# A change to a kernel

A Trainium2 kernel in raw Bass. Each change is traced through the code before it is run; then its result is given, and at the end why.

## The inputs

The reference program's inputs, by name, type and shape:

~~~text
x: float32 [64, 32, 128]
ctx_1024: float32 [64, 257, 128]
L0_xattn_Wv: float32 [128, 128]
L0_xattn_Wk: float32 [128, 128]
L0_xattn_Wq: float32 [128, 128]
L0_xattn_Wo: float32 [128, 128]
L0_xattn_bo: float32 [128]
L0_attn_W_dkv: float32 [128, 32]
L0_attn_W_uk: float32 [32, 512]
L0_attn_W_uv: float32 [32, 512]
L0_attn_W_dq: float32 [128, 64]
L0_attn_W_uq: float32 [64, 512]
L0_attn_W_qr: float32 [64, 256]
L0_attn_W_kr: float32 [128, 32]
L0_attn_W_out: float32 [512, 128]
L0_attn_idx_wq: float32 [128, 256]
L0_attn_idx_wk: float32 [128, 64]
L0_attn_idx_w: float32 [4]
L0_attn_raw_delta: float32 [16]
L0_ffn_w_router: float32 [8, 128]
L0_ffn_w_gate: float32 [8, 352, 128]
L0_ffn_w_up: float32 [8, 352, 128]
L0_ffn_w_down: float32 [8, 128, 352]
~~~

## The kernel

This version passes the check below. Parts that the changes do not touch are left out, as marked.

~~~python
import concourse.bass as bass
from concourse import mybir
from contextlib import ExitStack
import math
F32 = mybir.dt.float32
F32R = mybir.dt.float32r
ALU = mybir.AluOpType
ACT = mybir.ActivationFunctionType
AX = mybir.AxisListType
# ... lines 10 to 15 stand in the diff
T = B * L // 128
NH, DH, DR = 8, 64, 32
CKV, CQ = 32, 64
E, I = 8, 352
TB = 4
U = E * I // 128
PARTS = 3
# ... lines 23 to 30 left out
def bc(ap, shape):
    return ap.broadcast_to(shape)
def f(ap):
    return ap.bitcast(F32)
def counts(value):
    return not isinstance(value, int) or value > 0
def build(nc, x, ctxT, wq, wk, wv, wo, bo, w_dq, w_kv, w_uqT, w_ukT, w_uvT, w_qr, w_out, raw_delta,
          w_router, w_gate, w_up, w_down, ident, head_mask, cos_pos, sin_pos, own_sequence, expert_rank, expert_sel, out):
    held = ExitStack()
    with held:
        def sb(name, shape, dt=F32, stack=held):
            return stack.enter_context(nc.sbuf_tensor(name, shape, dt))
        def sem(name):
            return held.enter_context(nc.semaphore(name))
        X = sb("X", [128, T, D])
        I128 = sb("I128", [128, 128])
# ... lines 47 to 55 left out
        Wvo = sb("Wvo", [128, 2, D])
        cosT = sb("cosT", [128, 16])
        sinT = sb("sinT", [128, 16])
        BM = sb("BM", [128, 4])
        wrT = sb("wrT", [128, E])
        rank = sb("rank", [128, E])
        SELr = sb("SELr", [32, Q, 128], F32R)
        GW = sb("GW", [128, U, 128])
        UW = sb("UW", [128, U, 128])
        DW = sb("DW", [128, U, D])
        GH, GL = sb("GH", [128, U, 128], F32R), sb("GL", [128, U, 128], F32R)
        UH, UL = sb("UH", [128, U, 128], F32R), sb("UL", [128, U, 128], F32R)
        WH, WL = sb("WH", [128, U, D], F32R), sb("WL", [128, U, D], F32R)
# ... lines 69 to 94 stand in the diff
        cpos, spos = sb("cpos", [128, 16], F32, first), sb("spos", [128, 16], F32, first)
        uqT = sb("uqT", [DH, NH, CQ], F32, first)
        ukT = sb("ukT", [DH, NH, CKV], F32, first)
        uvT = sb("uvT", [DH, NH, CKV], F32, first)
        woutS = PT[0:DH, 0:2, :].rearrange("p a n -> p (a n)").rearrange("p (h d) -> p h d", h=NH)
        first.close()
        OUT = sb("OUT", [128, 4, D])
# ... lines 102 to 137 left out
        YS = sb("YS", [128, 512])
        PS = held.enter_context(nc.psum_tensor("PS", [128, 8, 512], F32))
        bank = [PS[:, i, :] for i in range(8)]
        in_x = [sem(f"in_x{n}") for n in range(4)]
        in_ident, in_sa, in_wqk, in_attn, in_moe, in_rot = (sem("in_" + n) for n in ("ident", "sa", "wqk", "attn", "moe", "rot"))
        in_ctx = [sem(f"in_ctx{j}") for j in range(4)]
# ... lines 144 to 162 stand in the diff
            "os", "o", "x2", "pe_ready", "kr", "ckv", "blocks")}
        c = {n: sem("c_" + n) for n in (
            "xe", "turned", "xeT", "xeH", "xeL", "logits", "tk", "pair", "comb", "combT", "ct", "cbm", "cb",
# ... lines 166 to 171 stand in the diff
            return 2 * i + s - 1
        LN_STEPS = 8
        def finish_norm(v, n):
            done = [LN_STEPS * n]
            def step(ins):
                ins.then_inc(ln_step, 1)
                done[0] += 1
                return done[0]
            half, dif, dev = lnt[:, 0, :], lnt[:, 1, :], lnt[:, 2, :]
            step(v.tensor_tensor(half, ST[:, :, 1], ST[:, :, 4], ALU.add))
            step(v.tensor_tensor(dif, ST[:, :, 1], ST[:, :, 4], ALU.subtract))
            n3 = step(v.tensor_tensor(dev, ST[:, :, 2], ST[:, :, 5], ALU.add))
            v.wait_ge(ln_step, n3)
            step(v.tensor_scalar(mean[:, :], half, 0.5, None, ALU.mult))
            step(v.scalar_tensor_tensor(out=lnt[:, 3, :], in0=dif, scalar=0.25, in1=dif, op0=ALU.mult, op1=ALU.mult))
            n6 = step(v.tensor_scalar(var[:, :], dev, 1.0 / D, EPS, ALU.mult, ALU.add))
            v.wait_ge(ln_step, n6)
            step(v.tensor_tensor(var[:, :], var[:, :], lnt[:, 3, :], ALU.add))
            v.wait_ge(std_ready, n + 1)
            n8 = step(v.reciprocal(rstd[:, :], std[:, :]))
# ... lines 192 to 197 left out
        def _(sp):
            sp.dma_start(small[:, 0, :], bc(raw_delta.unsqueeze(0), [128, 16])).then_inc(in_rot, 16)
            for dst, src in ((cpos, cos_pos), (spos, sin_pos), (BM, own_sequence)):
                sp.dma_start(dst[:, :], src).then_inc(in_rot, 16)
            for n in range(4):
                sp.dma_start(X[:, 4 * n:4 * n + 4, :], x[512 * n:512 * n + 512, :].rearrange("(t p) d -> p t d", p=128)).then_inc(in_x[n], 16)
            sp.dma_start(I128[:, :], ident).then_inc(in_ident, 16)
            for dst, src in ((WqS, wq), (WkS, wk), (WvS, wv), (WoS, wo), (HM, head_mask)):
                sp.dma_start(dst[:, :], src).then_inc(in_wqk, 16)
# ... lines 207 to 214 stand in the diff
                sp.dma_start(dst, src).then_inc(in_attn, 16)
            sp.dma_start(WA[:, :, 1, :], w_qr).then_inc(wqr_in, 16)
            sp.dma_start(WkvS[:, :], w_kv).then_inc(in_attn, 16)
            sp.dma_start(WdqS[:, :], w_dq).then_inc(in_attn, 16)
            for j in range(4):
                load_ctx(4 + j, j)
            sp.dma_start(GW[:, :, :], w_gate).then_inc(in_moe, 16)
            sp.dma_start(UW[:, :, :], w_up).then_inc(in_moe, 16)
            sp.dma_start(DW[:, :, :], w_down).then_inc(in_moe, 16)
            sp.dma_start(wrT[:, :], w_router).then_inc(in_moe, 16)
            sp.dma_start(rank[:, :], expert_rank).then_inc(in_moe, 16)
            with sp.Fori(2, T) as i:
                for j in range(4):
                    load_ctx(4 * i + j, j)
            sp.wait_ge(x1_stats, 2 * T)
            sp.dma_start(SEL[:, :, :], expert_sel).then_inc(in_sel, 16)
            sp.sem_inc(out_free, 1)
            with sp.Fori(0, TB) as tb:
                sp.wait_ge(c["out"], 4 * tb + 4)
                sp.dma_start(out[bass.ds(tb * 512, 512), :].rearrange("(t p) d -> p t d", p=128), OUT[:, :, :]).then_inc(stored, 16)
                sp.wait_ge(stored, 16 * tb + 16)
# ... lines 236 to 288 stand in the diff
                for s in range(2):
                    w = first_of(i, s)
                    g.wait_ge(b["ckv"], w)
                    if counts(w - 2):
                        g.wait_ge(b["pv"], w - 2)
                    g.tensor_tensor(CKB[:, s, :, :], bc(TT[:, s, 8, 0, :].unsqueeze(1), [128, 4, 32]),
                                    bc(BM[:, :].unsqueeze(2), [128, 4, 32]), ALU.mult).then_inc(b["blocks"], 1)
                for s in range(2):
                    w = first_of(i, s)
                    g.wait_ge(b["sp"], w)
                    full = [128, 9, 2, 16]
                    g.tensor_tensor(MS[:, s, :, :, :], SPL[:, s, :, :, :], bc(sinT[:, :].unsqueeze(1).unsqueeze(1), full), ALU.mult).then_inc(b["ms"], 1)
            def split_part(e, n, hi, lo, w):
                g.tensor_copy(hi, w).then_inc(c["w_hi"], 1)
                g.wait_ge(c["w_hi"], PARTS * e + n)
                g.tensor_tensor(lo, w, f(hi), ALU.subtract).then_inc(c["w_lo"], 1)
            def split_expert(e):
                for n, (w, hi, lo) in enumerate(((GW, GH, GL), (UW, UH, UL), (DW, WH, WL))):
                    at = bass.ds(I * e, I)
                    flat = lambda ap: ap[:, :, :].rearrange("p u d -> p (u d)")[:, at]
                    split_part(e, n + 1, flat(hi), flat(lo), flat(w))
            g.wait_ge(in_rot, 64)
# ... lines 311 to 313 left out
            with g.Fori(1, PAIRS) as i:
                first_stage(i)
                split_expert(i)
            def weighted(tb, n):
# ... lines 318 to 321 left out
                if counts(at - 1):
                    g.wait_ge(c["hL"], at - 1)
                g.tensor_tensor(hc[:, n % 2, :], hu[:, n % 2, :], CB[:, q % 2, :], ALU.mult).then_inc(c["hc"], 1)
# ... lines 325 to 328 left out
            with g.Fori(1, TB) as tb:
                for n in range(U):
                    weighted(tb, n)
        @block.scalar
        def _(a):
            a.wait_ge(in_rot, 64)
            a.activation(small[:, 1, :], small[:, 0, :], ACT.Exp, scale=-1.0).then_inc(rot_act, 1)
            a.wait_ge(rot_step, 5)
# ... lines 337 to 344 stand in the diff
                a.activation(XLT[:, 512 * n:512 * n + 512], bank[n][:, :], ACT.Copy).then_inc(ln_copied, 1)
            def scale_queries(n):
                a.wait_ge(q_ready, n + 1)
                a.activation(XL[:, 4 * n:4 * n + 4, :].rearrange("p t d -> p (t d)"), bank[n][:, :], ACT.Copy,
                             scale=XD ** -0.5).then_inc(q_scaled, 1)
            normed_out(0)
            for n in range(1, 4):
# ... lines 352 to 397 stand in the diff
                for j in range(4):
# ... lines 399 to 405 stand in the diff
                    a.wait_ge(b["turned"], first_of(i, s))
                    a.activation(xlT[:, s, :], bank[s][:, 0:128], ACT.Copy).then_inc(b["xlT"], 1)
            def softmax_exp(i):
                for s in range(2):
                    a.wait_ge(b["sub"], second_of(i, s))
                    a.activation(SE[:, s, :, :], SD[:, s, :, :], ACT.Exp, scale=(DH + DR) ** -0.5).then_inc(b["se"], 1)
            def softplus_exp(i):
                for s in range(2):
# ... lines 414 to 416 left out
                    a.activation(RR[:, s, 0:8, :], q[:, :, 1, :], ACT.Copy).then_inc(b["rr"], 1)
# ... lines 418 to 421 left out
                    a.activation(EX[:, s, :, :], AB[:, s, :, :], ACT.Exp, scale=-1.0).then_inc(b["exp"], 1)
            def softplus_log(i):
                for s in range(2):
                    w = first_of(i, s)
                    a.wait_ge(b["exp"], w)
                    a.activation(LG[:, s, :, :], EX[:, s, :, :], ACT.Ln, bias=1.0).then_inc(b["ln"], 1)
                for s in range(2):
                    q = bank[2 + s][:, :].rearrange("p (h c d) -> p h c d", c=2, d=32)
                    a.activation(TT[:, s, 0:8, 0, :], q[:, :, 0, :], ACT.Copy).then_inc(b["copied"], 1)
            def rotated(i):
                for s in range(2):
                    a.wait_ge(b["T"], first_of(i, s))
                    a.activation(XT[:, s, 0:4, :].rearrange("p a n -> p (a n)"), bank[2 + s][:, :], ACT.Copy).then_inc(b["xt_a"], 1)
            def step(i, before=True, after=True):
                if before:
                    softmax_exp(i)
                softplus_exp(i)
                if after:
                    normed_turned(i + 1)
                softplus_log(i)
                rotated(i)
            normed_turned(0)
            step(0, before=False)
            with a.Fori(1, PAIRS - 1) as i:
                step(i)
            step(PAIRS - 1, after=False)
            softmax_exp(PAIRS)
            root(a, 2)
            def whole(n):
                a.wait_ge(c["turned"], n + 1)
                a.activation(xeT[:, 512 * n:512 * n + 512], bank[n][:, :], ACT.Copy).then_inc(c["xeT"], 1)
            def upper(n):
                a.activation(xeH[:, 512 * n:512 * n + 512], bank[n][:, :], ACT.Copy).then_inc(c["xeH"], 1)
# ... lines 455 to 486 left out
            def block_of(tb, first=False):
                for n in range(U):
# ... lines 489 to 493 left out
                    if first and n in (1, 2):
                        for m in (2 * n - 2, 2 * n - 1):
                            a.wait_ge(c["combT"], m + 1)
                            a.activation(CT[:, 512 * m:512 * m + 512], bank[4 + m % 2][0:32, :], ACT.Copy).then_inc(c["ct"], 1)
# ... lines 498 to 502 left out
            with a.Fori(1, TB) as tb:
# ... lines 504 to 508 left out
        def _(v):
            v.wait_ge(in_rot, 64)
            v.wait_ge(rot_act, 1)
            sm = lambda n: small[:, n, :]
            v.tensor_scalar(sm(1), sm(1), 1.0, None, ALU.add).then_inc(rot_step, 1)
# ... lines 514 to 516 left out
            v.tensor_scalar(sm(2), sm(2), -math.pi, math.pi / 2, ALU.mult, ALU.add).then_inc(rot_step, 1)
            v.wait_ge(rot_step, 3)
            v.scalar_tensor_tensor(out=sm(4), in0=sm(2), scalar=-1.0, in1=sm(2), op0=ALU.mult, op1=ALU.max).then_inc(rot_step, 1)
            v.wait_ge(rot_step, 4)
            v.tensor_scalar(sm(4), sm(4), -1.0, math.pi / 2, ALU.mult, ALU.add).then_inc(rot_step, 1)
            v.wait_ge(rot_act, 3)
            v.scalar_tensor_tensor(out=sm(1), in0=sm(3), scalar=-2.0, in1=sm(5), op0=ALU.mult, op1=ALU.mult).then_inc(rot_step, 1)
            v.scalar_tensor_tensor(out=sm(2), in0=sm(3), scalar=2.0, in1=sm(3), op0=ALU.mult, op1=ALU.mult).then_inc(rot_step, 1)
            v.wait_ge(rot_step, 7)
            v.tensor_scalar(sm(2), sm(2), 1.0, None, ALU.subtract).then_inc(rot_step, 1)
            v.wait_ge(rot_step, 8)
            v.tensor_tensor(cosT[:, :], cpos[:, :], sm(2), ALU.mult).then_inc(rot_step, 1)
            v.tensor_tensor(sm(0), spos[:, :], sm(1), ALU.mult).then_inc(rot_step, 1)
            v.tensor_tensor(sinT[:, :], spos[:, :], sm(2), ALU.mult).then_inc(rot_step, 1)
            v.tensor_tensor(sm(3), cpos[:, :], sm(1), ALU.mult).then_inc(rot_step, 1)
            v.wait_ge(rot_step, 12)
            v.tensor_tensor(cosT[:, :], cosT[:, :], sm(0), ALU.subtract).then_inc(rot_step, 1)
            v.tensor_tensor(sinT[:, :], sinT[:, :], sm(3), ALU.add).then_inc(rot_step, 1)
            for t in range(T):
                if t % 4 == 0:
                    v.wait_ge(in_x[t // 4], 16)
                v.bn_stats(ST[:, t, :], X[:, t, :]).then_inc(x1_stats, 1)
            v.wait_ge(x1_stats, T)
# ... lines 540 to 615 stand in the diff
            with v.Fori(1, T - 1) as i:
                for j in range(4):
# ... lines 618 to 624 stand in the diff
            def normed_tiles(i):
                for s in range(2):
                    t = 2 * i + s
                    v.tensor_scalar(xl[:, s, :], X[:, bass.ds(t, 1), :].rearrange("p t d -> p (t d)"),
                                    mean[:, bass.ds(t, 1)], rstd[:, bass.ds(t, 1)], ALU.subtract, ALU.mult).then_inc(b["xl"], 1)
            def centred_scores(i):
                for s in range(2):
# ... lines 632 to 636 left out
                    v.tensor_reduce(nm8[:, s, :], SS[:, s, :, :], AX.X, ALU.max).then_inc(b["max"], 1)
                    v.wait_ge(b["max"], w)
                    v.tensor_tensor(SD[:, s, :, :], SS[:, s, :, :], bc(nm8[:, s, :].unsqueeze(2), [128, 8, 32]), ALU.subtract).then_inc(b["sub"], 1)
# ... lines 640 to 643 left out
            def keys_and_values(i):
                for s in range(2):
                    v.tensor_copy(RR[:, s, 8, :], bank[s][:, 256 + CKV:256 + CKV + DR]).then_inc(b["kr"], 1)
                    v.tensor_copy(TT[:, s, 8:10, 0, :], bc(bank[s][:, 256:256 + CKV].unsqueeze(1), [128, 2, 32])).then_inc(b["ckv"], 1)
            def probabilities(i):
                for s in range(2):
                    w = second_of(i, s)
                    v.wait_ge(b["se"], w)
                    v.tensor_reduce(s8[:, s, :], SE[:, s, :, :], AX.X, ALU.add).then_inc(b["sum"], 1)
# ... lines 653 to 655 left out
                    v.tensor_tensor(SN[:, s, :, :], SE[:, s, :, :], bc(r8[:, s, :].unsqueeze(2), [128, 8, 32]), ALU.mult).then_inc(b["norm"], 1)
# ... lines 657 to 662 left out
            def rotate(i):
                for s in range(2):
                    w = first_of(i, s)
                    v.wait_ge(b["ln"], w)
                    v.scalar_tensor_tensor(out=SPL[:, s, :, :, :].rearrange("p h a d -> p h (a d)"), in0=RR[:, s, :, :], scalar=0.0,
                                           in1=LG[:, s, :, :], op0=ALU.max, op1=ALU.add).then_inc(b["sp"], 1)
                for s in range(2):
                    v.wait_ge(b["sp"], first_of(i, s))
                    full = [128, 9, 2, 16]
                    v.tensor_tensor(MC[:, s, :, :, :], SPL[:, s, :, :, :], bc(cosT[:, :].unsqueeze(1).unsqueeze(1), full), ALU.mult).then_inc(b["mc"], 1)
                for s in range(2):
# ... lines 674 to 676 left out
                    v.tensor_tensor(TT[:, s, 0:9, 1, 0:16], MC[:, s, :, 0, :], MS[:, s, :, 1, :], ALU.subtract).then_inc(b["rot"], 1)
# ... lines 678 to 680 left out
            def residual2(i):
                for s in range(2):
                    v.wait_ge(b["o"], second_of(i, s))
                    xt = X[:, bass.ds(2 * i + s - 2, 1), :].rearrange("p t d -> p (t d)")
                    v.tensor_tensor(xt, bank[6 + s][:, 128:256], xt, ALU.add).then_inc(b["x2"], 1)
                for s in range(2):
                    v.wait_ge(b["x2"], second_of(i, s))
                    xt = X[:, bass.ds(2 * i + s - 2, 1), :].rearrange("p t d -> p (t d)")
# ... lines 689 to 693 left out
            def step(i, before=True, after=True):
                keys_and_values(i)
                if after:
                    normed_tiles(i + 1)
                if before:
                    centred_scores(i)
                    probabilities(i)
                if before:
                    weighted_turned(i)
                rotate(i)
                if after:
                    compressed(i + 1)
                if before:
                    residual2(i)
                rotated_keys(i)
# ... lines 709 to 761 left out
            comb_step(v.tensor_tensor(comb[:, :, E:2 * E], K(9), f(cHi[:, :, :]), ALU.subtract))
            def multiplied(tb, n):
# ... lines 764 to 766 left out
                if counts(at - 1):
                    v.wait_ge(c["hc"], at - 1)
                v.tensor_tensor(hu[:, n % 2, :], bank[2 + n % 2][:, :], sg[:, n % 2, :], ALU.mult).then_inc(c["hu"], 1)
            def hidden_low(tb, n):
# ... lines 771 to 773 left out
                v.tensor_tensor(hL[:, slot(o), :], hc[:, o % 2, :], f(hH[:, slot(o), :]), ALU.subtract).then_inc(c["hL"], 1)
            def result(tb):
                v.wait_ge(c["yT"], tb)
                v.wait_ge(out_free, tb)
                for n in range(4):
                    v.tensor_tensor(OUT[:, n, :], bank[5][:, 128 * n:128 * n + 128],
                                    X[:, bass.ds(4 * (tb - 1) + n, 1), :].rearrange("p t d -> p (t d)"), ALU.add).then_inc(c["out"], 1)
# ... lines 781 to 784 left out
            with v.Fori(1, TB) as tb:
# ... lines 786 to 794 left out
        def _(t):
            t.wait_ge(in_ident, 16)
            def turn_x(n):
                for m in range(4):
                    t.wait_ge(ln_out, 4 * n + m + 1)
                    ins = t.transpose(bank[n][:, 128 * m:128 * m + 128], XL[:, 4 * n + m, :], I128[:, :])
                ins.then_inc(ln_turned, 1)
            def project_queries(n):
                t.wait_ge(ln_copied, n + 1)
                t.matmul(bank[n][:, :], WqS[:, :], XLT[:, 512 * n:512 * n + 512], start=True, stop=True).then_inc(q_ready, 1)
            turn_x(0)
            t.wait_ge(in_wqk, 96)
            for n in range(1, 4):
                turn_x(n)
                project_queries(n - 1)
            project_queries(3)
            def absorb():
                t.wait_ge(in_attn, 16 * 6)
# ... lines 813 to 914 stand in the diff
                    t.wait_ge(absorbed_out, 2)
                step(k, k, 0)
            with t.Fori(1, T - 1) as i:
                for j in range(4):
                    step(4 * i + j, j, i)
            for k in range(B - 4, B):
                step(k, k % 4, T - 1, True)
            weigh(B - 1, 3)
            project_out(T - 1)
            t.wait_ge(wqr_in, 16)
            t.wait_ge(x1_ready, T)
            def turn_normed(i):
                for s in range(2):
                    t.wait_ge(b["xl"], first_of(i, s))
                    t.transpose(bank[s][:, 0:128], xl[:, s, :], I128[:, :]).then_inc(b["turned"], 1)
            def latent_scores(i):
                for s in range(2):
# ... lines 932 to 935 left out
                    for j in range(4):
                        for r in range(2):
                            rows, q = slice(64 * r, 64 * r + 64), slice(32 * j, 32 * j + 32)
                            ins = t.matmul(bank[4 + 2 * r + s][32 * j:32 * j + 32, 0:128],
                                           XT[rows, s, 4, q], XT[rows, s, 0:4, q], start=True, stop=True)
# ... lines 941 to 946 left out
            def queries(i):
# ... lines 948 to 975 left out
            def step(i, before=True, after=True):
                if before:
                    latent_scores(i)
                if after:
                    turn_normed(i + 1)
                queries(i)
                if before:
                    weigh_compressed(i)
                if after:
                    compress(i + 1)
                if before:
                    latent_out(i)
                turn_rotated(i)
# ... lines 989 to 1119 left out
~~~

## The check

Each version is built for the chip and then run in the instruction-level simulator with its race detector on. The run must end, and the outputs must be finite and agree with the reference within bounds. A version can fail by a data race, a semaphore race, a deadlock, NaN or inf, wrong values, a read of memory that it has not written, or a refusal by the build. The simulator fills memory that was never written with NaN and refuses most reads of bytes that still belong to an earlier tile. The race detector takes semaphore waits and drains, with what follows from them, as order. Queue order serves between TensorE's matmuls and transposes, except in the row-tile case below; on another engine it does not order a compute instruction's write after an earlier compute instruction's read, whatever the distance. It also counts as data races, when nothing orders them, two engines on one PSUM bank and 32-partition quadrant, reads included; two matmuls from different row tiles of one tiling mode into one bank and quadrant; and two Pool instructions in which different Q7 cores both read or both write the same 16 partitions, the cores being counted from each operand's start partition. A wait on an engine's compute instruction covers its earlier compute instructions. Most reads of SBUF or PSUM bytes last written under another tensor's name are refused, padding included.

## Change 1, to the kernel above

~~~diff
--- before.py
+++ after.py
@@ -10,6 +10,7 @@
 B, L, D = 64, 32, 128
 S = 257
 SP = 258
+SQ = 260
 KC = SP // 3
 XH, XD = 16, 8
 G = 4
@@ -69,26 +70,22 @@
         first = ExitStack()
         XL = sb("XL", [128, T, D], F32, first)
         XLT = sb("XLT", [128, T * 128], F32, first)
-        QH = sb("QH", [128, T * 128], F32R, first)
-        QL = sb("QL", [128, T * 128], F32R, first)
-        CR = sb("CR", [128, 4, S], F32, first)
-        CHi = sb("CHi", [128, 4, SP], F32R, first)
-        CLo = sb("CLo", [128, 4, SP], F32R, first)
-        KH = sb("KH", [128, 2, SP], F32R, first)
-        KL = sb("KL", [128, 2, SP], F32R, first)
+        CR = sb("CR", [128, 4, SP], F32, first)
+        KS = sb("KS", [128, 2, SP], F32, first)
         V = sb("V", [KC, 4, 3, D], F32, first)
-        QMH = sb("QMH", [128, 4, G, L], F32R, first)
-        QML = sb("QML", [128, 4, G, L], F32R, first)
-        PR = sb("PR", [128, 2, G, SP], F32, first)
+        QM = sb("QM", [128, 4, G, L], F32, first)
+        PR = sb("PR", [128, 2, G, SQ], F32, first)
+        HALF = sb("HALF", [128, G, SQ // 2], F32, first)
+        QUART = sb("QUART", [128, G, SQ // 4], F32, first)
         PT = sb("PT", [KC, 3, 512], F32, first)
         nmax = sb("nmax", [128, G], F32, first)
-        rsum = sb("rsum", [128, G], F32, first)
-        rinv = sb("rinv", [128, G], F32, first)
+        rsum, rinv = sb("rsum", [128, G], F32, first), sb("rinv", [128, G], F32, first)
+        RI = sb("RI", [128, G, L], F32, first)
+        RM = sb("RM", [128, G, L], F32, first)
         OM = sb("OM", [128, G, L], F32, first)
+        O2 = sb("O2", [128, 2, L], F32, first)
         OT = sb("OT", [128, 128], F32, first)
         WqS, WkS, WvS, WoS = (sb(n, [128, 128], F32, first) for n in ("WqS", "WkS", "WvS", "WoS"))
-        WkH, WkL = sb("WkH", [128, 128], F32R, first), sb("WkL", [128, 128], F32R, first)
-        WvH, WvL = sb("WvH", [128, 128], F32R, first), sb("WvL", [128, 128], F32R, first)
         boB = sb("boB", [128, D], F32, first)
         HM = sb("HM", [128, G], F32, first)
         small = sb("small", [128, 6, 16], F32, first)
@@ -144,19 +141,20 @@
         ln_step, std_ready, ln_out = sem("ln_step"), sem("std_ready"), sem("ln_out")
         x1_stats, x2_stats = sem("x1_stats"), sem("x2_stats")
         ln_turned, ln_copied = sem("ln_turned"), sem("ln_copied")
-        q_ready, q_scaled, q_hi, q_lo = sem("q_ready"), sem("q_scaled"), sem("q_hi"), sem("q_lo")
-        w_split, pad_set = sem("w_split"), sem("pad_set")
-        pool_normed = sem("pool_normed")
+        q_ready, q_scaled = sem("q_ready"), sem("q_scaled")
+        pad_set = sem("pad_set")
         x_biased = sem("x_biased")
         rot_step, rot_act = sem("rot_step"), sem("rot_act")
         absorbed, absorbed_out = sem("absorbed"), sem("absorbed_out")
         in_sel = sem("in_sel")
         sel_ready, wqr_in = sem("sel_ready"), sem("wqr_in")
-        ctx_hi, ctx_lo, qm_hi, qm_lo = sem("ctx_hi"), sem("ctx_lo"), sem("qm_hi"), sem("qm_lo")
-        k_proj, v_proj, k_hi, k_lo, v_copied = sem("k_proj"), sem("v_proj"), sem("k_hi"), sem("k_lo"), sem("v_copied")
-        scores, max_ready, exped, sums_inv, normed = sem("scores"), sem("max_ready"), sem("exped"), sem("sums_inv"), sem("normed")
-        p_turned, pt_act, pt_dve = sem("p_turned"), sem("pt_act"), sem("pt_dve")
-        pv_done, o_masked, o_summed, wo_done, x1_ready = sem("pv_done"), sem("o_masked"), sem("o_summed"), sem("wo_done"), sem("x1_ready")
+        qm_ready, k_proj, v_proj, k_copied, v_copied = sem("qm_ready"), sem("k_proj"), sem("v_proj"), sem("k_copied"), sem("v_copied")
+        scores, max_ready, exped, p_halved, p_quartered, p_summed, sums_inv = (sem("scores"), sem("max_ready"), sem("exped"), sem("p_halved"),
+            sem("p_quartered"), sem("p_summed"), sem("sums_inv"))
+        p_turned, pt_act, pt_dve, i_spread, r_turned, r_copied = (sem("p_turned"), sem("pt_act"), sem("pt_dve"),
+            sem("i_spread"), sem("r_turned"), sem("r_copied"))
+        pv_done, o_masked, o_halved, o_summed, wo_done, x1_ready = (sem("pv_done"), sem("o_masked"), sem("o_halved"),
+            sem("o_summed"), sem("wo_done"), sem("x1_ready"))
         b = {n: sem("b_" + n) for n in (
             "xl", "turned", "xlT", "cqT", "kv", "q", "rr", "abs", "exp", "ln", "copied", "sp", "mc", "ms",
             "rot", "dup", "T", "xt_a", "xt_v", "s", "ss", "max", "sub", "se", "sum", "inv", "norm", "pt", "pv",
@@ -166,6 +164,8 @@
             "zero", "gate", "up", "silu", "hu", "hc", "hH", "hL", "down", "ys", "yT", "out", "w_hi", "w_lo")}
         stored, out_free = sem("stored"), sem("out_free")
         PAIRS = T // 2
+        def turned_bank(j, ch):
+            return bank[4 + (3 * j + ch) % 2]
         def first_of(i, s):
             return 2 * i + s + 1
         def second_of(i, s):
@@ -207,8 +207,8 @@
             sp.dma_start(boB[:, :], bc(bo.unsqueeze(0), [128, D])).then_inc(in_wqk, 16)
             def load_ctx(k, j):
                 if not isinstance(k, int) or k >= 4:
-                    sp.wait_ge(ctx_lo, k - 3)
-                sp.dma_start(CR[:, j, :], ctxT[:, bass.ds(k * S, S)]).then_inc(in_ctx[j], 16)
+                    sp.wait_ge(v_proj, k - 3)
+                sp.dma_start(CR[:, j, 0:S], ctxT[:, bass.ds(k * S, S)]).then_inc(in_ctx[j], 16)
             for j in range(4):
                 load_ctx(j, j)
             for dst, src in ((uqT[:, :, :], w_uqT), (ukT[:, :, :], w_ukT), (uvT[:, :, :], w_uvT), (woutS, w_out)):
@@ -236,53 +236,70 @@
                 sp.sem_inc(out_free, 1)
         @block.gpsimd
         def _(g):
-            g.memset(f(CHi[:, :, S:SP]), 0.0).then_inc(pad_set, 1)
-            g.memset(f(CLo[:, :, S:SP]), 0.0).then_inc(pad_set, 1)
-            g.memset(PR[:, :, :, S:SP], 0.0).then_inc(pad_set, 1)
-            def split_context(k, j):
-                g.tensor_copy(CHi[:, j, 0:S], CR[:, j, :]).then_inc(ctx_hi, 1)
-                g.wait_ge(ctx_hi, k + 1)
-                g.tensor_tensor(CLo[:, j, 0:S], CR[:, j, :], f(CHi[:, j, 0:S]), ALU.subtract).then_inc(ctx_lo, 1)
+            g.memset(CR[:, :, S:SP], 0.0).then_inc(pad_set, 1)
+            g.memset(PR[:, :, :, S:SQ], 0.0).then_inc(pad_set, 1)
+            queries = XL[:, :, :].rearrange("p t d -> p (t d)")
             def mask_queries(k, j):
-                mask = bc(HM[:, :].unsqueeze(2), [128, G, L])
-                g.tensor_tensor(QMH[:, j, :, :], bc(f(QH[:, bass.ds(k * L, L)]).unsqueeze(1), [128, G, L]), mask,
-                                ALU.mult).then_inc(qm_hi, 1)
-                g.tensor_tensor(QML[:, j, :, :], bc(f(QL[:, bass.ds(k * L, L)]).unsqueeze(1), [128, G, L]), mask,
-                                ALU.mult).then_inc(qm_lo, 1)
-            def prepare(i, j):
-                k = 4 * i + j
-                g.wait_ge(in_ctx[j], 16 * i + 16)
-                g.wait_ge(v_proj, k - 3)
-                g.wait_ge(scores, 4 * k - 12)
-                mask_queries(k, j)
-                split_context(k, j)
-            def normalise(k, j):
+                if counts(4 * k - 12):
+                    g.wait_ge(scores, 4 * k - 12)
+                g.tensor_tensor(QM[:, j, :, :], bc(queries[:, bass.ds(k * L, L)].unsqueeze(1), [128, G, L]),
+                                bc(HM[:, :].unsqueeze(2), [128, G, L]), ALU.mult).then_inc(qm_ready, 1)
+            def halve(k, j):
+                half = SQ // 2
+                if counts(k):
+                    g.wait_ge(p_quartered, k)
+                for gr in (0, 2):
+                    g.wait_ge(exped, 4 * k + gr + 2)
+                    g.tensor_tensor(HALF[:, gr:gr + 2, :], PR[:, j % 2, gr:gr + 2, 0:half], PR[:, j % 2, gr:gr + 2, half:SQ],
+                                    ALU.add).then_inc(p_halved, 1)
+            def quarter(k):
+                half = SQ // 4
+                g.wait_ge(p_halved, 2 * k + 2)
+                if counts(k):
+                    g.wait_ge(p_summed, k)
+                g.tensor_tensor(QUART[:, :, :], HALF[:, :, 0:half], HALF[:, :, half:2 * half], ALU.add).then_inc(p_quartered, 1)
+            def spread_inverses(k):
                 g.wait_ge(sums_inv, k + 1)
-                for gr in range(2, G):
-                    g.tensor_tensor(PR[:, j % 2, gr, 0:S], PR[:, j % 2, gr, 0:S], bc(rinv[:, gr:gr + 1], [128, S]),
-                                    ALU.mult).then_inc(pool_normed, 1)
-            for j in range(2):
-                g.wait_ge(in_ctx[j], 16)
-                split_context(j, j)
+                if counts(k):
+                    g.wait_ge(r_turned, k)
+                shape = [128, G, 4, XD]
+                g.tensor_tensor(RI[:, :, :].rearrange("p g (h d) -> p g h d", d=XD), bc(BM[:, :].unsqueeze(1).unsqueeze(3), shape),
+                                bc(rinv[:, :].unsqueeze(2).unsqueeze(3), shape), ALU.mult).then_inc(i_spread, 1)
+            def sum_heads(k, j, unit):
+                g.wait_ge(o_masked, k + 1)
+                if counts(k):
+                    g.wait_ge(o_summed, k)
+                g.tensor_tensor(O2[:, :, :], OM[:, 0:2, :], OM[:, 2:4, :], ALU.add).then_inc(o_halved, 1)
+                g.wait_ge(o_halved, k + 1)
+                if j == 0 and counts(unit):
+                    g.wait_ge(wo_done, unit)
+                g.tensor_tensor(OT[:, L * j:L * j + L], O2[:, 0, :], O2[:, 1, :], ALU.add).then_inc(o_summed, 1)
+            def step(k, j, unit, last=False):
+                halve(k, j)
+                quarter(k)
+                if not isinstance(k, int) or k >= 1:
+                    sum_heads(k - 1, (j - 1) % 4, unit - (j == 0))
+                if not last:
+                    mask_queries(k + 4, j)
+                spread_inverses(k)
             g.wait_ge(in_wqk, 96)
-            g.wait_ge(q_lo, 1)
-            mask_queries(0, 0)
-            for j in range(2, 4):
-                g.wait_ge(in_ctx[j], 16)
-                split_context(j, j)
-            for j in range(1, 4):
+            g.wait_ge(in_rot, 64)
+            g.wait_ge(q_scaled, 1)
+            for j in range(4):
                 mask_queries(j, j)
             g.wait_ge(ln_out, T)
             for n in range(4):
                 s = slice(4 * n, 4 * n + 4)
                 g.tensor_tensor(X[:, s, :], X[:, s, :], bc(boB[:, :].unsqueeze(1), [128, 4, D]), ALU.add).then_inc(x_biased, 1)
-            g.wait_ge(q_lo, 4)
-            with g.Fori(1, T) as i:
+            g.wait_ge(q_scaled, 4)
+            for k in range(4):
+                step(k, k, 0)
+            with g.Fori(1, T - 1) as i:
                 for j in range(4):
-                    prepare(i, j)
-                    normalise(4 * i - 4 + j, j)
-            for j in range(4):
-                normalise(B - 4 + j, j)
+                    step(4 * i + j, j, i)
+            for k in range(B - 4, B):
+                step(k, k % 4, T - 1, True)
+            sum_heads(B - 1, 3, T - 1)
             g.wait_ge(in_sel, 16)
             g.tensor_copy(SELr[:, :, :], SEL[:, :, :]).then_inc(sel_ready, 1)
             def first_stage(i):
@@ -337,8 +354,6 @@
             a.activation(small[:, 3, :], small[:, 2, :], ACT.Sin).then_inc(rot_act, 1)
             a.activation(small[:, 5, :], small[:, 4, :], ACT.Sin).then_inc(rot_act, 1)
             a.wait_ge(in_wqk, 96)
-            a.activation(WkH[:, :], WkS[:, :], ACT.Copy).then_inc(w_split, 1)
-            a.activation(WvH[:, :], WvS[:, :], ACT.Copy).then_inc(w_split, 1)
             root(a, 0)
             def normed_out(n):
                 a.wait_ge(ln_turned, n + 1)
@@ -352,46 +367,52 @@
                 normed_out(n)
                 scale_queries(n - 1)
             scale_queries(3)
-            def k_high(k, j):
+            def k_copy(k, j):
                 a.wait_ge(k_proj, k + 1)
                 if counts(4 * k - 4):
                     a.wait_ge(scores, 4 * k - 4)
-                a.activation(KH[:, j % 2, :], bank[7][:, 0:SP], ACT.Copy).then_inc(k_hi, 1)
+                a.activation(KS[:, j % 2, :], bank[7][:, 0:SP], ACT.Copy).then_inc(k_copied, 1)
             def v_copy(k, j):
                 a.wait_ge(v_proj, k + 1)
                 if counts(k - 3):
                     a.wait_ge(pv_done, k - 3)
-                a.activation(V[:, j, :, :], PS[0:KC, 0:3, 384:512], ACT.Copy).then_inc(v_copied, 1)
-            def exps(k, j):
-                if counts(3 * k - 3):
-                    a.wait_ge(p_turned, 3 * k - 3)
-                for gr in range(G):
+                a.activation(V[:, j, :, :].rearrange("p c d -> p (c d)"), bank[6][0:KC, 0:3 * D], ACT.Copy).then_inc(v_copied, 1)
+            def exps(k, j, groups):
+                if 0 in groups:
+                    if counts(3 * k - 3):
+                        a.wait_ge(p_turned, 3 * k - 3)
+                    if counts(2 * k - 2):
+                        a.wait_ge(p_halved, 2 * k - 2)
+                for gr in groups:
                     a.wait_ge(max_ready, 4 * k + gr + 1)
-                    if gr == 0:
-                        if counts(k):
-                            a.wait_ge(sums_inv, k)
-                    a.activation(PR[:, j % 2, gr, 0:S], bank[gr][:, 0:S], ACT.Exp, bias=nmax[:, gr:gr + 1],
-                                 accum_out=rsum[:, gr:gr + 1]).then_inc(exped, 1)
-            def turned_copy(k, ch):
-                a.wait_ge(p_turned, 3 * k + ch + 1)
+                    a.activation(PR[:, j % 2, gr, 0:S], bank[gr][:, 0:S], ACT.Exp, bias=nmax[:, gr:gr + 1]).then_inc(exped, 1)
+            def turned_copy(k, j):
+                a.wait_ge(p_turned, 3 * k + 2)
                 if counts(k):
                     a.wait_ge(pv_done, k)
-                a.activation(PT[:, ch, :], bank[4 + ch][0:KC, :], ACT.Copy).then_inc(pt_act, 1)
+                a.activation(PT[:, 1, :], turned_bank(j, 1)[0:KC, :], ACT.Copy).then_inc(pt_act, 1)
+            def inverses_copy(k):
+                a.wait_ge(r_turned, k + 1)
+                if counts(k):
+                    a.wait_ge(o_masked, k)
+                a.activation(RM[:, :, :].rearrange("p h q -> p (h q)"), bank[6][:, 384:512], ACT.Copy).then_inc(r_copied, 1)
             def step(k, j, last=False):
-                if not isinstance(k, int) or k >= 1:
-                    turned_copy(k - 1, 2)
-                if not last or k + 1 < B:
-                    exps(k + 1, j + 1)
-                turned_copy(k, 0)
+                more = not last or k + 1 < B
+                if more:
+                    exps(k + 1, j + 1, (0,))
                 if not last or k + 2 < B:
                     v_copy(k + 2, (j + 2) % 4)
+                if more:
+                    exps(k + 1, j + 1, (1, 2, 3))
+                turned_copy(k, j)
                 if not last or k + 3 < B:
-                    k_high(k + 3, j + 3)
+                    k_copy(k + 3, j + 3)
+                inverses_copy(k)
             for k in range(2):
-                k_high(k, k)
+                k_copy(k, k)
                 v_copy(k, k)
-            exps(0, 0)
-            k_high(2, 2)
+            exps(0, 0, (0, 1, 2, 3))
+            k_copy(2, 2)
             for k in range(4):
                 step(k, k)
             with a.Fori(1, T - 1) as i:
@@ -399,7 +420,6 @@
                     step(4 * i + j, j)
             for k in range(B - 4, B):
                 step(k, k % 4, True)
-            turned_copy(B - 1, 2)
             root(a, 1)
             def normed_turned(i):
                 for s in range(2):
@@ -540,76 +560,58 @@
             finish_norm(v, 0)
             for t in range(T):
                 v.tensor_scalar(XL[:, t, :], X[:, t, :], mean[:, t:t + 1], rstd[:, t:t + 1], ALU.subtract, ALU.mult).then_inc(ln_out, 1)
-            v.wait_ge(w_split, 2)
-            v.tensor_tensor(WkL[:, :], WkS[:, :], f(WkH[:, :]), ALU.subtract).then_inc(w_split, 1)
-            v.tensor_tensor(WvL[:, :], WvS[:, :], f(WvH[:, :]), ALU.subtract).then_inc(w_split, 1)
-            for n in range(4):
-                v.wait_ge(q_scaled, n + 1)
-                qs = XL[:, 4 * n:4 * n + 4, :].rearrange("p t d -> p (t d)")
-                v.tensor_copy(QH[:, 512 * n:512 * n + 512], qs).then_inc(q_hi, 1)
-                v.wait_ge(q_hi, n + 1)
-                v.tensor_tensor(QL[:, 512 * n:512 * n + 512], qs, f(QH[:, 512 * n:512 * n + 512]), ALU.subtract).then_inc(q_lo, 1)
-            def k_low(k, j):
-                v.wait_ge(k_hi, k + 1)
-                v.tensor_tensor(KL[:, j % 2, :], bank[7][:, 0:SP], f(KH[:, j % 2, :]), ALU.subtract).then_inc(k_lo, 1)
             def maxima(k):
                 if counts(4 * k):
                     v.wait_ge(exped, 4 * k)
                 for gr in range(G):
                     v.wait_ge(scores, 4 * k + gr + 1)
                     v.tensor_reduce(nmax[:, gr:gr + 1], bank[gr][:, 0:S], AX.X, ALU.max, negate=True).then_inc(max_ready, 1)
-            def normalise(k, j):
-                v.wait_ge(exped, 4 * k + 4)
-                if counts(2 * k):
-                    v.wait_ge(pool_normed, 2 * k)
+            def sum_quarters(k):
+                v.wait_ge(p_quartered, k + 1)
+                if counts(k):
+                    v.wait_ge(sums_inv, k)
+                v.tensor_reduce(rsum[:, :], QUART[:, :, :], AX.X, ALU.add).then_inc(p_summed, 1)
+            def invert_sums(k):
+                v.wait_ge(p_summed, k + 1)
+                if counts(k):
+                    v.wait_ge(i_spread, k)
                 v.reciprocal(rinv[:, :], rsum[:, :]).then_inc(sums_inv, 1)
-                v.wait_ge(sums_inv, k + 1)
-                for gr in range(2):
-                    v.tensor_scalar(PR[:, j % 2, gr, 0:S], PR[:, j % 2, gr, 0:S], rinv[:, gr:gr + 1], None,
-                                    ALU.mult).then_inc(normed, 1)
-            def turned_copy(k):
-                v.wait_ge(p_turned, 3 * k + 2)
+            def turned_copy(k, j, ch):
+                v.wait_ge(p_turned, 3 * k + ch + 1)
                 if counts(k):
                     v.wait_ge(pv_done, k)
-                v.tensor_copy(PT[:, 1, :], bank[5][0:KC, :]).then_inc(pt_dve, 1)
-            def own_blocks(k, j, unit):
+                v.tensor_copy(PT[:, ch, :], turned_bank(j, ch)[0:KC, :]).then_inc(pt_dve, 1)
+            def own_blocks(k):
                 v.wait_ge(pv_done, k + 1)
+                v.wait_ge(r_copied, k + 1)
                 if counts(k):
                     v.wait_ge(o_summed, k)
-                o = bank[7][:, 384:512].rearrange("p (h q) -> p h q", h=G)
-                v.tensor_tensor(OM[:, :, :], o, bc(HM[:, :].unsqueeze(2), [128, G, L]), ALU.mult).then_inc(o_masked, 1)
-                v.wait_ge(o_masked, k + 1)
-                if j == 0:
-                    if counts(unit):
-                        v.wait_ge(wo_done, unit)
-                v.tensor_reduce(OT[:, L * j:L * j + L], OM[:, :, :].rearrange("p h q -> p q h"), AX.X, ALU.add).then_inc(o_summed, 1)
+                v.tensor_tensor(OM[:, :, :], bank[7][:, 384:512].rearrange("p (h q) -> p h q", h=G), RM[:, :, :],
+                                ALU.mult).then_inc(o_masked, 1)
             def residual(unit):
                 v.wait_ge(wo_done, unit + 1)
                 xt = X[:, bass.ds(unit, 1), :].rearrange("p t d -> p (t d)")
-                v.tensor_tensor(xt, bank[3][:, 384:512], xt, ALU.add).then_inc(x1_ready, 1)
+                v.tensor_tensor(xt, bank[6][:, 384:512], xt, ALU.add).then_inc(x1_ready, 1)
                 v.wait_ge(x1_ready, unit + 1)
                 v.bn_stats(ST[:, bass.ds(unit, 1), :].rearrange("p t s -> p (t s)"), xt).then_inc(x1_stats, 1)
             def step(k, j, unit, last=False):
+                later = not isinstance(k, int) or k >= 1
+                if later:
+                    turned_copy(k - 1, (j - 1) % 4, 2)
+                if j == 1 and (not isinstance(unit, int) or unit >= 1):
+                    residual(unit - 1)
                 if not last or k + 1 < B:
                     maxima(k + 1)
-                if not isinstance(k, int) or k >= 1:
-                    own_blocks(k - 1, (j - 1) % 4, unit - (j == 0))
-                if not last or k + 1 < B:
-                    normalise(k + 1, j + 1)
-                turned_copy(k)
-                if j == 0 and (not isinstance(unit, int) or unit >= 1):
-                    residual(unit - 1)
-                if not last or k + 3 < B:
-                    k_low(k + 3, j + 3)
-            k_low(0, 0)
-            k_low(1, 1)
+                sum_quarters(k)
+                invert_sums(k)
+                if later:
+                    own_blocks(k - 1)
+                turned_copy(k, j, 0)
             maxima(0)
             v.wait_ge(absorbed, 1)
             v.tensor_copy(WA[:, :, 0, :], bank[5][0:CQ, 0:NH * 32].rearrange("p (h d) -> p h d", h=NH)).then_inc(absorbed_out, 1)
             v.wait_ge(absorbed, 2)
             v.tensor_copy(Wvo[:, :, :].rearrange("p r n -> p (r n)"), bank[6][:, 0:256]).then_inc(absorbed_out, 1)
-            normalise(0, 0)
-            k_low(2, 2)
             v.wait_ge(x_biased, 4)
             for k in range(4):
                 step(k, k, 0)
@@ -618,7 +620,8 @@
                     step(4 * i + j, j, i)
             for k in range(B - 4, B):
                 step(k, k % 4, T - 1, True)
-            own_blocks(B - 1, 3, T - 1)
+            turned_copy(B - 1, 3, 2)
+            own_blocks(B - 1)
             residual(T - 1)
             v.wait_ge(x1_stats, 2 * T)
             finish_norm(v, 1)
@@ -813,102 +816,89 @@
                 for h in range(NH):
                     ins = t.matmul(bank[5][0:CQ, 32 * h:32 * h + 32], uqT[:, h, :], ukT[:, h, :], start=True, stop=True)
                 ins.then_inc(absorbed, 1)
+                t.wait_ge(v_copied, 2)
                 for h in range(NH):
                     hp, r = h // 2, h % 2
                     ins = t.matmul(bank[6][32 * hp:32 * hp + 32, 128 * r:128 * r + 128], uvT[:, h, :], woutS[:, h, :], start=True, stop=True)
                 ins.then_inc(absorbed, 1)
-            def project_keys(k, j):
-                t.wait_ge(ctx_lo, k + 1)
-                if counts(k):
-                    t.wait_ge(k_lo, k)
+            def project_keys(k, j, unit):
+                t.wait_ge(in_ctx[j % 4], 16 * (unit + j // 4) + 16)
+                if counts(k):
+                    t.wait_ge(k_copied, k)
                 if counts(k - 3):
                     t.wait_ge(o_masked, k - 3)
-                hi, lo = CHi[:, j, :], CLo[:, j, :]
-                for n, (w, c_) in enumerate(((WkH, hi), (WkL, hi), (WkH, lo))):
-                    ins = t.matmul(bank[7][:, 0:SP], w[:, :], c_, start=(n == 0), stop=(n == 2))
-                ins.then_inc(k_proj, 1)
-            def project_values(k, j, scored=True):
-                hi, lo = CHi[:, j, :], CLo[:, j, :]
+                t.matmul(bank[7][:, 0:SP], WkS[:, :], CR[:, j % 4, :], start=True, stop=True).then_inc(k_proj, 1)
+            def project_values(k, j):
                 if counts(k):
                     t.wait_ge(v_copied, k)
+                if counts(k - 2):
+                    t.wait_ge(r_copied, k - 2)
                 for ch in range(3):
-                    s = slice(KC * ch, KC * ch + KC)
-                    if scored:
-                        t.wait_ge(exped, 4 * k - 3 + ch)
-                    for n, (w, c_) in enumerate(((WvH, hi), (WvL, hi), (WvH, lo))):
-                        ins = t.matmul(bank[ch][0:KC, 384:512], c_[:, s], w[:, :], start=(n == 0), stop=(n == 2))
+                    ins = t.matmul(bank[6][0:KC, D * ch:D * ch + D], CR[:, j, KC * ch:KC * ch + KC], WvS[:, :], start=True, stop=True)
                 ins.then_inc(v_proj, 1)
-            def score(k, j, done=0):
-                t.wait_ge(qm_lo, k + 1)
-                t.wait_ge(k_lo, k + 1)
-                t.wait_ge(v_copied, 2 if isinstance(k, int) and k == 0 else k + 1)
+            def score(k, j):
+                t.wait_ge(qm_ready, k + 1)
+                t.wait_ge(k_copied, k + 1)
+                if counts(4 * k):
+                    t.wait_ge(exped, 4 * k)
                 for gr in range(G):
                     rows = slice(32 * gr, 32 * gr + 32)
-                    if isinstance(k, int) and k == 1 and gr == 0:
-                        t.wait_ge(exped, 4)
-                    if gr == 3 and counts(done):
-                        t.wait_ge(x1_ready, done)
-                    qh, ql = (q[rows, j % 4, :, :].rearrange("p h q -> p (h q)") for q in (QMH, QML))
-                    kh, kl = KH[rows, j % 2, :], KL[rows, j % 2, :]
-                    for n, (q, kk) in enumerate(((qh, kh), (ql, kh), (qh, kl))):
-                        ins = t.matmul(bank[gr][:, 0:SP], q, kk, start=(n == 0), stop=(n == 2))
-                    ins.then_inc(scores, 1)
+                    t.matmul(bank[gr][:, 0:SP], QM[rows, j % 4, :, :].rearrange("p h q -> p (h q)"), KS[rows, j % 2, :],
+                             start=True, stop=True).then_inc(scores, 1)
             def turn(k, j, ch):
-                if ch == 1:
+                t.wait_ge(exped, 4 * k + 4)
+                if ch == 0:
                     if counts(k):
-                        t.wait_ge(pt_dve, k)
-                else:
-                    if counts(2 * k - 1 + ch // 2):
-                        t.wait_ge(pt_act, 2 * k - 1 + ch // 2)
+                        t.wait_ge(pt_act, k)
+                elif counts(2 * k + ch - 1):
+                    t.wait_ge(pt_dve, 2 * k + ch - 1)
                 for gr in range(G):
-                    if ch == 0 and gr % 2 == 0:
-                        if gr == 0:
-                            t.wait_ge(normed, 2 * k + 2)
-                        else:
-                            t.wait_ge(pool_normed, 2 * k + 2)
-                    ins = t.transpose(bank[4 + ch][0:KC, 128 * gr:128 * gr + 128],
+                    ins = t.transpose(turned_bank(j, ch)[0:KC, 128 * gr:128 * gr + 128],
                                       PR[:, j % 2, gr, KC * ch:KC * ch + KC], I128[:, :])
                 ins.then_inc(p_turned, 1)
+            def turn_inverses(k):
+                t.wait_ge(i_spread, k + 1)
+                t.wait_ge(v_copied, min(k + 3, B) if isinstance(k, int) else k + 3)
+                t.transpose(bank[6][:, 384:512], RI[:, :, :].rearrange("p g r -> p (g r)"), I128[:, :]).then_inc(r_turned, 1)
             def weigh(k, j):
-                t.wait_ge(k_lo, min(k + 4, B) if isinstance(k, int) else k + 4)
+                t.wait_ge(k_copied, min(k + 4, B) if isinstance(k, int) else k + 4)
                 if counts(k):
                     t.wait_ge(o_masked, k)
+                t.wait_ge(pt_act, k + 1)
+                t.wait_ge(pt_dve, 2 * k + 2)
                 for ch in range(3):
-                    if ch == 1:
-                        t.wait_ge(pt_dve, k + 1)
-                    else:
-                        t.wait_ge(pt_act, 2 * k + 1 + ch // 2)
                     for gr in range(G):
                         ins = t.matmul(bank[7][32 * gr:32 * gr + 32, 384:512], V[:, j, ch, 32 * gr:32 * gr + 32],
                                        PT[:, ch, 128 * gr:128 * gr + 128], start=(ch == 0), stop=(ch == 2))
                 ins.then_inc(pv_done, 1)
             def project_out(unit):
                 t.wait_ge(o_summed, 4 * unit + 4)
-                t.wait_ge(exped, min(16 * unit + 24, 4 * B) if isinstance(unit, int) else 16 * unit + 24)
-                t.matmul(bank[3][:, 384:512], OT[:, :], WoS[:, :], start=True, stop=True).then_inc(wo_done, 1)
+                t.wait_ge(r_copied, min(4 * unit + 5, B) if isinstance(unit, int) else 4 * unit + 5)
+                t.matmul(bank[6][:, 384:512], OT[:, :], WoS[:, :], start=True, stop=True).then_inc(wo_done, 1)
             def step(k, j, unit, last=False):
                 if not last or k + 1 < B:
-                    score(k + 1, j + 1, done=unit if j == 1 else 0)
+                    score(k + 1, j + 1)
+                if not last or k + 2 < B:
+                    if j == 1 and (not isinstance(unit, int) or unit >= 1):
+                        t.wait_ge(x1_ready, unit)
+                    project_values(k + 2, (j + 2) % 4)
                 if not isinstance(k, int) or k >= 1:
                     weigh(k - 1, (j - 1) % 4)
                 turn(k, j, 0)
                 turn(k, j, 1)
-                if not last or k + 2 < B:
-                    project_values(k + 2, (j + 2) % 4)
                 if not last or k + 3 < B:
-                    project_keys(k + 3, (j + 3) % 4)
+                    project_keys(k + 3, j + 3, unit)
                 turn(k, j, 2)
+                turn_inverses(k)
                 if j == 0 and (not isinstance(unit, int) or unit >= 1):
                     project_out(unit - 1)
-            t.wait_ge(w_split, 4)
-            t.wait_ge(pad_set, 3)
+            t.wait_ge(pad_set, 2)
             for k in range(2):
-                project_keys(k, k)
-                if k == 0:
-                    t.wait_ge(q_scaled, 4)
-                project_values(k, k, False)
+                project_keys(k, k, 0)
+                project_values(k, k)
+            t.wait_ge(q_scaled, 4)
             score(0, 0)
-            project_keys(2, 2)
+            project_keys(2, 2, 0)
             absorb()
             for k in range(4):
                 if k == 0:
~~~

### Trace

**1. Hunks in order.**
- Constants: SQ = 260.
- Buffers: the F32R splits (QH/QL, CHi/CLo, KH/KL, QMH/QML, WkH/L, WvH/L) go. CR widens to SP. KS, QM, HALF, QUART, RI, RM and O2 are added, and PR becomes SQ wide.
- Semaphores are renamed or added: qm_ready, k_copied, p_halved, p_quartered, p_summed, i_spread, r_turned, r_copied, o_halved.
- `turned_bank` alternates banks 4 and 5.
- SP: context reload gates on `v_proj`.
- Pool: pads, query masks, sum tree, RI, head sums.
- ACT: K/V copies, exps without `accum_out`, PT chunk 1, RM copy.
- DVE: maxima, sums, reciprocal, PT chunks 0 and 2, OM, residual from bank 6.
- PE: fp32 projections, V and the RI transpose in bank 6, output projection in bank 6.

**2. Space and first writers.** More is removed than added: QH and QL alone are 16 KiB per partition, while RI, RM, QM, HALF, QUART and O2 together come to about 6.5 KiB. CR columns 0:257 come from DMA and column 257 from the Pool memset; PE waits `pad_set, 2`. PR columns 257:260 are zeroed on Pool and later read by Pool in `halve(0)`. Is that ordered, given that Pool order is no barrier? `halve` waits `exped, 2`. The exps follow max_ready, then scores, then PE's wait on `pad_set, 2`, so a chain of semaphores closes it. ACT and DVE touch only 0:S of the score banks.

**3. Context buffer.** `project_keys(k+3, j+3, unit)` waits `in_ctx[(j+3)%4]` for 16*(unit+(j+3)//4)+16. At k=0 this is slot 3, value 16; at k=1, slot 0, value 32; at k=60, unit 15, slot 3, value 256. All match the load count. The reload of k waits `v_proj, k-3`, so `project_values(k-4)` is complete, and keys(k-4) came earlier on PE. Only one DMA is in flight per semaphore.

**4. Meaning of the new normalisation.** PR rows are (h,q) and rinv is [(h,q), g]. RI[p,g,(h d)] = BM[p,h]*rinv[p,g], with 4*XD = 32 = L. If BM marks p//32, its transpose is RM[(g,h,d),(h0,q)], which is rinv where h0 = h and zero elsewhere. Multiplying bank 7 by RM both masks and scales. O2 and OT then add the four h slices. The contents of own_sequence are not printed, but its use in CKB (four blocks of a 128-token tile) fits this meaning. The sum tree 260 to 130 to 65 covers 257 values plus three zeros.

**5. Legality.** The RI operands have three free dims, as `full` has elsewhere. Pool touches only SBUF. PE writes fp32 PSUM: 258 columns in bank 7, 384 for V and 128 for RI in bank 6, each within 2 KiB. Every bank 6 product is a single start/stop, so clearing the bits loses no sum. In bank 7 the accumulation in `weigh` has no `project_keys` inside it. Score row tile gr writes only bank gr.

**6. Banks 4/5.** The sequence number is 3k+ch. Chunk 0 of k reuses the bank of chunk 1 of k-1, copied by ACT: `pt_act, k`. Chunk 1 reuses the bank of chunk 2 of k-1: `pt_dve, 2k`. Chunk 2 reuses that of chunk 0 of k: `pt_dve, 2k+1`. The wrap from j=3 (11, odd) to j=0 (0, even) keeps alternating. The absorb result in bank 5 is guarded by `absorbed_out, 2`.

**7. Bank 6, the riskiest.** Its writers in the steps are V, RI and the output projection; ACT and DVE read it.
- `project_values(k+2)` waits v_copied k+2 and r_copied k, so the copies of V(k+1) and RM(k-1) are finished.
- `turn_inverses(k)` waits v_copied k+3.
- `project_out(unit-1)` at k=4*unit waits r_copied 4*unit+1.
- DVE's residual then reads, and at j=1 PE waits `x1_ready, unit` before V is written. At k=61, project_values(63) still exists, so the wait is executed.

Does k=62 lose its guard, with no project_values(64)? `turn_inverses(62)` waits i_spread 63 and v_copied 64. Pool issues `spread_inverses(62)` after `sum_heads(61)`, which waited o_masked 62, and DVE's `own_blocks(61)` had waited r_copied 62. The ACT read is ordered by that chain. k=63 goes the same way with r_copied 63.

**8. Bank 7.** `weigh(k-1)` waits k_copied k+3, covering keys(k+2), and o_masked k-1. `project_keys(k+3)` waits o_masked k. ACT's copy and DVE's mask never overlap, since each write between them waits for the other reader. The tail weigh(63) waits k_copied 64.

**9. SBUF reuse.**
- PR: exps(k) waits p_turned 3k-3 and p_halved 2k-2, exactly slot k-2.
- KS: scores 4k-4. QM: scores 4k-12. V: pv_done k-3. PT: pv_done k for chunks of k.
- HALF: p_quartered k. QUART: p_summed k. rsum: sums_inv k. rinv: i_spread k. RI: r_turned k.
- RM: o_masked k. OM and O2: o_summed k. OT: wo_done unit at j=0.
- nmax: exped 4k.

V is visible to weigh(61) through v_copied 64 in `turn_inverses(61)`.

**10. Can step k deadlock?** PE's score(k+1) needs k_copied k+2, given in ACT step k-1. DVE's maxima follow, then ACT group 0, then v_copy. PE's weigh(k-1) needs pt_dve 2k, which is the first act of DVE step k. Pool's sum tree needs only exped 4k+4, so DVE reaches `own_blocks(k-1)` with pv_done k and r_copied k. That frees project_keys(k+3) and Pool's `sum_heads(k-1)`, then spread. DVE's chunk-0 copy frees turn(k,2). `turn_inverses` gets i_spread k+1, and ACT's inverses_copy needs o_masked k. `project_out` gets o_summed k. At j=1, sum_heads with j=0 needs wo_done unit, produced at the end of the preceding PE step. No cycle appears.

**11. Prologue.** ACT runs k_copy and v_copy for 0 and 1, exps(0), then k_copy(2), against PE keys/values 0 and 1, score(0), keys(2), absorb. PE waits q_scaled 4 before score(0) overwrites banks 0 to 3, and v_copied 2 before absorb uses bank 6. Pool masks 0 to 3 read XL columns below 128, inside the first scaled block; mask 4 onward follows q_scaled 4. Bias adds follow ln_out T. BM is covered by in_rot 64, HM by in_wqk 96.

**12. Handing over reused space.** The layout of the `first` buffers, beneath those placed after `first.close()`, shifts. SEL's DMA waits x1_stats 2T. The last residual waits wo_done 16, behind Pool's OT. DVE also waited r_copied 64 and pv_done 64, so every reader in ACT, PE and Pool is covered. Pool's next stage follows in_sel, and PE's follows x1_ready T. The lines of the later phase left out cannot be checked, but they are unchanged.

**13. Weighing.** No fault was found. The riskiest access is the RI transpose into bank 6 at k=62 and 63, closed by `g.wait_ge(o_masked, k + 1)` ahead of `spread_inverses`, with `v.wait_ge(r_copied, k + 1)` behind it. The remaining doubt is in unseen lines. The forecast is that the version passes.

Verdict before the run: it passes the check (chance of passing: 84 in 100).

### Result

The version passed the check. It also gave the right result on a Trainium2 chip.

## Why change 1 passed

A near version failed with a data race:

~~~text
PsumBankConflict: PSUM bank conflict (core 0): PE WRITE(PS) and the earlier Activation READ(PS) both use PSUM bank 7, partitions 0-31, and nothing orders them: the earlier instruction is Activation instruction #29 and engine PE is only synchronized with Activation instructions through #28.
Prior Instruction I-899 : ACT Activation wait:S[scores]>=8 out=[dt.float32@KS_set+258:[[516, 128], [1, 258]]] in=[dt.float32@PS_set+3584:[[4096, 128], [1, 258]], 0, 1, 0] func=ActivationFunctionType.Copy  update:S[k_copied]++1
[cut]
~~~

From that version to this one:

~~~diff
--- before.py
+++ after.py
@@ -406,7 +406,7 @@
                     exps(k + 1, j + 1, (1, 2, 3))
                 turned_copy(k, j)
-                inverses_copy(k)
                 if not last or k + 3 < B:
                     k_copy(k + 3, j + 3)
+                inverses_copy(k)
             for k in range(2):
                 k_copy(k, k)
@@ -862,5 +862,5 @@
                 t.transpose(bank[6][:, 384:512], RI[:, :, :].rearrange("p g r -> p (g r)"), I128[:, :]).then_inc(r_turned, 1)
             def weigh(k, j):
-                t.wait_ge(k_copied, min(k + 3, B) if isinstance(k, int) else k + 3)
+                t.wait_ge(k_copied, min(k + 4, B) if isinstance(k, int) else k + 4)
                 if counts(k):
                     t.wait_ge(o_masked, k)
~~~

The easiest place to break is PSUM bank 7. PE's `weigh(k, j)` writes columns 384:512 while ACT's `k_copy` may still read columns 0:258. Disjoint columns do not help: by the PSUM page, two engines on one bank and quadrant collide.

PE issues `project_keys(3)` in step 0 and `weigh(0)` in step 1. This version waits `k_copied` for min(0+4, B) = 4, which is `k_copy(3)`.

The near version waited for 3, which covers only `k_copy(2)`. Its message names that unordered read: a Copy from PS_set+3584 (bank 7) into KS_set+258 (slot 1), with `wait:S[scores]>=8`. Since 4·3−4 = 8, this is `k_copy(3)`, #29. The PE instruction is cut from the message; it is likely `weigh(0)`.

"Through #28" also fits the near order. There `inverses_copy(0)` came before `k_copy(3)`, and PE's `project_values(3)` waits `r_copied` for 1, so that wait stopped short of the copy. Here `k_copy(3)` comes before `inverses_copy(0)`, so the same wait covers it too. Which of the two edits alone would suffice is not run.

The other direction is held by `t.wait_ge(o_masked, k - 3)` in `project_keys`.

The trace in hindsight. The forecast was right. Step 8 decided it: `weigh(k-1)` waits k_copied k+3, which covers `k_copy(k+2)`. Step 13 ranked bank 6 as riskier, while the near failure lay in bank 7.

Step 10 has two false statements. "k_copied k+2, given in ACT step k-1": `k_copy(k+1)` raises it to k+2, in ACT step k-2. "needs only exped 4k+4": `quarter` also waits `p_summed` k, from DVE. Neither creates a cycle.

Step 4 guessed the contents of `own_sequence`, and step 12 rested on left-out later lines; the pass settles both for this check.

To carry over. When a PSUM bank is shared by one engine's copy and a later PE write, check that the wait count reaches the newest copy, at the first trip and the last. When copies are reordered, recheck what waits on neighbouring copies cover.
